# A change to a kernel

A Trainium2 kernel in raw Bass. Each change is traced through the code before it is run; then its result is given, and at the end why.

## The inputs

From the reference program:

~~~python
kernel_name = 'mk_gnn_resnorm_d2_gnn_r8_0943e0'
~~~

The reference program's inputs, by name, type and shape:

~~~text
x: float32 [12500, 64]
src: int32 [200000]
dst: int32 [200000]
edge_attr_32: float32 [200000, 32]
L0_gnn_u: float32 [1]
L0_gnn_W1f: float32 [96, 128]
L0_gnn_b1f: float32 [128]
L0_gnn_W2f: float32 [128, 64]
L0_gnn_b2f: float32 [64]
L0_gnn_W1p: float32 [96, 128]
L0_gnn_b1p: float32 [128]
L0_gnn_W2p: float32 [128, 64]
L0_gnn_b2p: float32 [64]
L0_gnn_Wc1: float32 [128, 128]
L0_gnn_bc1: float32 [128]
L0_gnn_Wc2: float32 [128, 64]
L0_gnn_bc2: float32 [64]
L1_gnn_Wl0: float32 [64, 64]
L1_gnn_bl0: float32 [64]
L1_gnn_Wr0: float32 [64, 64]
L1_gnn_Wl1: float32 [64, 64]
L1_gnn_bl1: float32 [64]
L1_gnn_Wr1: float32 [64, 64]
~~~

## The kernel

This version passes the check below. Parts that the changes do not touch are left out, as marked.

~~~python
from contextlib import ExitStack
import concourse.bass as bass
from concourse import mybir
F32 = mybir.dt.float32
I32 = mybir.dt.int32
ALU = mybir.AluOpType
ACT = mybir.ActivationFunctionType
AX_X = mybir.AxisListType.X
P = 128
N = 12500
E = 200000
D = 64
DE = 32
H = 128
TILES = 4
GROUP = TILES * P
GROUPS = -(-E // GROUP)
LAST = E - GROUP
OVERLAP = (GROUPS - 1) * GROUP - LAST
PAIRS = (GROUPS - 1) // 2
W = 64
NW = N + W
CH = 500
CP, CQ = 125, 4
CHUNKS = N // CH
# ... lines 26 to 41 stand in the diff
    h1 = nc.dram_tensor("h1", [N, D], F32).ap()
    ctx = ExitStack()
    with ctx:
        def sb(name, shape, dt=F32):
            return ctx.enter_context(nc.sbuf_tensor(name, shape, dt))
        stage = [ExitStack()]
        def tmp(name, shape, dt=F32):
            return stage[0].enter_context(nc.sbuf_tensor(name, shape, dt))
        stage_sems = []
        def tsem(name):
            stage_sems.append(stage[0].enter_context(nc.semaphore(name)))
            return stage_sems[-1]
# ... lines 54 to 65 left out
        def sem(name):
            return ctx.enter_context(nc.semaphore(name))
        bank = [ps(f"bank{i}", [P, 512]) for i in range(8)]
        acc = sb("acc", [P, NW])
        cnt = sb("cnt", [D, NW])
        ident = sb("ident", [P, P])
        mean = sb("mean", [D, D])
        triu = sb("triu", [P, P])
        ones = sb("ones", [P, D])
        window = sb("window", [P, W])
        window_i = sb("window_i", [P, W], I32)
# ... lines 77 to 84 stand in the diff
        b2pcol = sb("b2pcol", [D, 1])
        wc1 = sb("wc1", [2 * D, H])
        bc1col = sb("bc1col", [H, 1])
        wc2 = sb("wc2", [H, D])
        bc2col = sb("bc2col", [D, 1])
        wc2c = sb("wc2c", [H, D])
        xc = sb("xc", [D + 1, D])
        wlr = sb("wlr", [D, 2, 2 * D])
        wlT = sb("wlT", [D, 2, D])
        wrT = sb("wrT", [D + 1, 2, D])
        inv = sb("inv", [CP, CHUNKS, CQ])
        src_i = sb("src_i", [P, GROUPS, TILES], I32)
        rel0 = sb("rel0", [P, GROUPS, TILES])
        rel = sb("rel", [P, GROUPS, TILES])
        base0 = sb("base0", [1, GROUPS])
        base = sb("base", [1, GROUPS])
        base_i = sb("base_i", [1, GROUPS], I32)
# ... lines 102 to 120 stand in the diff
            (wrT[D:D + 1, 0, :], row(bl0)), (wrT[D:D + 1, 1, :], row(bl1)),
        ]
        def natural(t):
            return t.rearrange("k (p q) -> k q p", q=CQ)
        def slots(t):
            return t.rearrange("k (q p) -> k q p", q=CQ)
        src_g = tmp("src_g", [98, 4, GROUP], I32)
        dst_g = tmp("dst_g", [98, 4, GROUP], I32)
        src_f = src_g[:, :, :].bitcast(F32)
        dst_f = dst_g[:, :, :].bitcast(F32)
        low = tmp("low", [98, 4])
        high = tmp("high", [98, 4])
        span = tmp("span", [98, 4])
        spans = tmp("spans", [1, GROUPS])
        widest = tmp("widest", [1, 1])
        widest_i = tmp("widest_i", [1, 1], I32)
        more_i = tmp("more_i", [1, 1], I32)
        lastrows = LOADS[3]
# ... lines 139 to 158 stand in the diff
                def load_x(c):
                    if c >= NB:
                        sp.wait_ge(sA_t, c - NB + 1)
# ... lines 162 to 201 stand in the diff
                nc.gpsimd.memset(triu[:, :], 1.0).then_inc(s_iota, 1)
                nc.gpsimd.memset(ones[:, :], 1.0).then_inc(s_const, 1)
                nc.gpsimd.memset(mean[:, :], 1.0 / D).then_inc(s_const, 1)
                nc.gpsimd.memset(eps[:, :], EPS_LN).then_inc(s_const, 1)
                nc.gpsimd.iota(window_i[:, :], pattern=[[1, W]], base=0, channel_multiplier=0).then_inc(s_iota, 1)
                nc.gpsimd.iota(dump_i[:, :], pattern=[[0, 1]], base=N, channel_multiplier=1).then_inc(s_iota, 1)
                pool.wait_ge(s_iota, 4)
                nc.gpsimd.affine_select(out=ident[:, :], in_=ident[:, :], compare_op=ALU.not_equal, fill=1.0,
                                        base=0, pattern=[[-1, P]], channel_multiplier=1).then_inc(s_const, 1)
                nc.gpsimd.memset(zero[:, :], 0.0).then_inc(sA_zero, 1)
                nc.gpsimd.affine_select(out=triu[:, :], in_=triu[:, :], compare_op=ALU.is_ge, fill=0.0,
                                        base=0, pattern=[[1, P]], channel_multiplier=-1).then_inc(s_const, 1)
                nc.gpsimd.tensor_copy(window[:, :], window_i[:, :]).then_inc(s_const, 1)
                nc.gpsimd.tensor_copy(dump[:, :], dump_i[:, :]).then_inc(s_const, 1)
                pool.wait_ge(sA_zero, 1)
                for q in range(TILES):
# ... lines 218 to 269 stand in the diff
                                 ident[0:D, 0:D])
                pe.transpose(bank[6][0:D, 2 * H:3 * H], wc2[:, :], ident[:, :]).then_inc(s_wt, 1)
                pe.wait_ge(s_wtc, 1)
# ... lines 273 to 316 stand in the diff
                                      None, ALU.subtract).then_inc(s_rel, 1)
# ... lines 318 to 324 stand in the diff
                dve.wait_ge(s_float, 4)
                dve.wait_ge(s_const, 7)
# ... lines 327 to 356 stand in the diff
                dve.tensor_copy(widest_i[:, :], widest[:, :]).then_inc(s_row, 1)
                dve.wait_ge(s_row, 3)
                dve.tensor_single_scalar(more_i[:, :], widest_i[:, :], W.bit_length() - 1, ALU.logical_shift_right).then_inc(s_row, 1)
                dve.wait_ge(s_row, 4)
                dve.tensor_scalar(rounds_i[:, :], more_i[:, :], 1, None, ALU.add).then_inc(s_row, 1)
# ... lines 362 to 387 stand in the diff
            return edge_sems[-1]
        s_prep = esem("s_prep")
        s_wedge = esem("s_wedge")
        s_ea = [esem(f"s_ea{b}") for b in range(2)]
        s_win = [esem(f"s_win{b}") for b in range(2)]
        s_gat = [sem(f"s_gat{b}") for b in range(2)]
        s_sc = [sem(f"s_sc{q}") for q in range(TILES)]
        gathered = [16 * TILES * (PAIRS + 1), 16 * TILES * PAIRS]
# ... lines 396 to 401 stand in the diff
        s_eu = esem("s_eu")
        s_away = esem("s_away")
# ... lines 404 to 410 stand in the diff
        s_hf = esem("s_hf")
        s_hp = esem("s_hp")
        s_sb = esem("s_sb")
        s_R = esem("s_R")
        s_T = esem("s_T")
        s_F = esem("s_F")
        s_P = esem("s_P")
        s_M = esem("s_M")
        s_D = esem("s_D")
        s_S = esem("s_S")
        def over_groups(eng, step, first=0):
# ... lines 422 to 427 left out
        def final(g):
            return isinstance(g, int) and g == GROUPS - 1
        def windows(dve, done):
            dve.tensor_scalar(base_i[:, :], base[:, :], float(N), None, ALU.min).then_inc(done, 1)
        def next_windows(dve):
            dve.tensor_scalar(rel[:, :, :], rel[:, :, :], -float(W), None, ALU.add)
            dve.tensor_scalar(base[:, :], base[:, :], float(W), None, ALU.add)
        ea_main = ea[0:(GROUPS - 1) * GROUP, :].rearrange("(g p q) f -> g p q f", p=P, q=TILES)
        ea_last = ea[LAST:E, :].rearrange("(p q) f -> p q f", q=TILES)
        window_b = window[:, :].unsqueeze(1).to_broadcast([P, TILES, W])
        with nc.Fori(0, rounds) as r:
            with nc.Block() as block:
# ... lines 440 to 470 stand in the diff
                        if not (isinstance(g, int) and g == 0):
                            for q in range(TILES):
# ... lines 473 to 475 left out
                        pool.sem_inc(s_scdone, 1)
                        for q in range(TILES):
                            pool.indirect_dma_start(
                                out=future[q][:, :],
                                out_offset=bass.IndirectOffsetOnAxis(ap=sidx[:, b, q:q + 1], axis=0),
                                in_=sbuf[:, b, q, :], in_offset=None, compute_op=ALU.add).then_inc(s_sc[q], 16)
                    over_groups(pool, step)
                    for q in range(TILES):
# ... lines 484 to 489 stand in the diff
                    dve.wait_ge(s_prep, 3)
                    dve.scalar_tensor_tensor(out=inwin[:, :, :], in0=rel[:, :, :], scalar=float(W), in1=inwin[:, :, :],
                                             op0=ALU.is_lt, op1=ALU.mult).then_inc(s_prep, 1)
                    dve.wait_ge(s_prep, 4)
# ... lines 494 to 500 stand in the diff
                    def add_sums(g):
                        at = dve.value_load(base_i[0:1, g:g + 1] if isinstance(g, int)
                                            else base_i[0:1, bass.DynSlice(g, 1)], min_val=0, max_val=N)
                        if not (isinstance(g, int) and g == 0):
                            dve.wait_ge(s_acc, 2 * g)
                        dve.wait_ge(s_S, g + 1)
# ... lines 507 to 509 left out
                        dve.tensor_tensor(v, v, psS[0:D, W:2 * W], ALU.add).then_inc(s_acc, 1)
                    def step(g, pair, b, early):
                        if not final(g):
                            dve.tensor_copy(gidx[:, 1 - b, :], col(src_i, g + 1)).then_inc(s_gidx, 1)
                        if not early:
                            dve.wait_ge(s_R, g - 1)
# ... lines 516 to 522 stand in the diff
                        dve.tensor_scalar(away[:, b, :], skey[:, b, :], dump[:, 0:1], None, ALU.subtract).then_inc(s_away, 1)
                        if not early:
                            dve.wait_ge(s_D, g - 1)
                        dve.wait_ge(s_R, g + 1)
                        for q in range(TILES):
                            dve.scalar_tensor_tensor(out=equal[:, b, q, :], in0=psR[:, q * P:(q + 1) * P],
# ... lines 529 to 535 left out
                        dve.scalar_tensor_tensor(out=pick[:, b, :], in0=later[:, b, :], scalar=1.0, in1=away[:, b, :],
                                                 op0=ALU.is_equal, op1=ALU.mult).then_inc(s_pick, 1)
                        if not early:
                            dve.wait_ge(s_scdone, g)
                        dve.wait_ge(s_pick, g + 1)
# ... lines 541 to 557 stand in the diff
                @block.scalar
                def _(act):
                    def step(g, pair, b, early):
# ... lines 561 to 571 stand in the diff
                        act.copy(sbuf[:, b, :, :], psD[:, 0:TILES * D].rearrange("p (q d) -> p q d", q=TILES)).then_inc(s_sb, 1)
                    over_groups(act, step)
                @block.tensor
                def _(pe):
                    def sums(g, b):
                        if not (isinstance(g, int) and g == 0):
# ... lines 578 to 590 stand in the diff
                            pe.wait_ge(s_eu, 4 * g)
                        pe.wait_ge(s_sm, g + 1)
                        for q in range(TILES):
                            last = pe.transpose(psR[:, q * P:(q + 1) * P],
                                                skey[:, b, q:q + 1].to_broadcast([P, P]), ident[:, :])
                        last.then_inc(s_R, 1)
                        pe.wait_ge(s_ea[b], 16 * pair + 16)
                        if not first:
# ... lines 599 to 618 stand in the diff
                        pe.wait_ge(s_hf, g + 1)
                        for q in range(TILES):
                            last = pe.matmul(psM[:, q * D:(q + 1) * D], hidf[:, b, q * P:(q + 1) * P], w2f[:, :],
                                             start=True, stop=True)
                        last.then_inc(s_M, 1)
# ... lines 624 to 635 left out
        def stages(*works):
            for t in range(CHUNKS + len(works) - 1):
                for s in reversed(range(len(works))):
                    if works[s] and 0 <= t - s < CHUNKS:
                        works[s](t - s)
# ... lines 641 to 646 left out
        def chunk(t, c):
            return t[:, c * CH:(c + 1) * CH]
# ... lines 649 to 658 left out
        fsum, past, flow, hidc, xT_b, yc, sq, var, x1T_b, rows = buffers(
            "c", ("fsum", CP, CQ * D), ("past", D, CH), ("flow", 2 * D, CH), ("hidc", H, CH), ("xTb", D + 1, CH),
            ("yc", CP, CQ * D), ("sq", CP, CQ * D), ("var", CP, CQ), ("x1Tb", D, CH), ("rows", CP, CQ * D))
# ... lines 662 to 664 left out
        c_xT = [tsem(f"c_xT{b}") for b in range(NB)]
        c_stT = [tsem(f"c_stT{b}") for b in range(NB)]
        c_st = [tsem(f"c_st{b}") for b in range(NB)]
        psP, psFu, psH, psO, psTr, psC, psI = bank[0:7]
        with nc.Block() as block:
            @block.sync
            def _(sp):
                def load_futures(c):
                    if c >= NB:
                        sp.wait_ge(c_sum, c - NB + 1)
                    for k in range(TILES):
                        sp.dma_start(fut[:, c % NB, k, :], future_c[k][c]).then_inc(c_fut[c % NB], 16)
# ... lines 677 to 683 stand in the diff
                def store_T(c):
                    sp.wait_ge(c_x1T, c + 1)
                    sp.dma_start(x1T[c], x1T_b[:, c % NB, :]).then_inc(c_stT[c % NB], 16)
                stages(load_futures, None, load_x, None, None, None, None, store_rows, store_T)
                all_stored(sp, c_st)
                all_stored(sp, c_stT)
            @block.gpsimd
            def _(pool):
                def sum_tables(c):
                    b = c % NB
                    pool.wait_ge(c_fut[b], 16 * TILES * (c // NB + 1))
                    if c >= NB:
                        pool.wait_ge(c_F, c - NB + 1)
                    pool.tensor_tensor(fsum[:, b, :], fut[:, b, 0, :], fut[:, b, 1, :], ALU.add).then_inc(c_s1, 1)
                    pool.wait_ge(c_s1, c + 1)
# ... lines 699 to 705 stand in the diff
                def past_side(c):
# ... lines 707 to 709 left out
                    dve.wait_ge(c_P, c + 1)
                    dve.scalar_tensor_tensor(out=past[:, b, :], in0=chunk(cnt, c), scalar=b2pcol[:, 0:1],
                                             in1=psP[0:D, 0:CH], op0=ALU.mult, op1=ALU.add).then_inc(c_past, 1)
# ... lines 713 to 735 left out
                def normal(c):
# ... lines 737 to 742 left out
                    dve.wait_ge(c_rs, c + 1)
# ... lines 744 to 752 stand in the diff
                    if c >= NB:
                        act.wait_ge(c_H, c - NB + 1)
                    act.wait_ge(c_F, c + 1)
                    act.copy(natural(flow[D:2 * D, c % NB, :]), slots(psFu[0:D, 0:CH])).then_inc(c_fT, 1)
# ... lines 757 to 834 left out
        for layer in range(2):
# ... lines 836 to 845 left out
            t_gidx = lsem("gidx")
            t_open = lsem("open")
            t_oh = lsem("oh")
            t_S = lsem("S")
            t_acc = lsem("acc")
# ... lines 851 to 853 left out
                    def _(pool):
                        def step(g, pair, b, early):
                            pool.wait_ge(t_gidx, g + 1)
                            if not early:
                                pool.wait_ge(t_S, g - 1)
                            pool.sem_inc(t_open, 1)
                            for q in range(TILES):
                                pool.indirect_dma_start(
                                    out=gb1[:, b, q, :], out_offset=None, in_=frm[:, :],
                                    in_offset=bass.IndirectOffsetOnAxis(ap=gidx[:, b, q:q + 1], axis=0)).then_inc(t_gat[b], 16)
                        over_groups(pool, step)
# ... lines 865 to 891 left out
                    def _(pe):
                        def step(g, pair, b, early):
                            if not early:
                                pe.wait_ge(t_acc, g - 1)
                            pe.wait_ge(t_oh, g + 1)
                            pe.wait_ge(t_gat[b], r * gathered[b] + (64 * pair + 64))
                            pe.sem_inc(t_open, 1)
                            for q in range(TILES):
                                last = pe.matmul(bank[b][0:D, 0:W], gb1[:, b, q, :], oneh[:, b, q, :],
                                                 start=(q == 0), stop=(q == TILES - 1))
                            last.then_inc(t_S, 1)
                        over_groups(pe, step)
# ... lines 904 to 919 left out
            with nc.Block() as block:
                @block.sync
                def _(sp):
# ... lines 923 to 939 left out
                    if layer == 0:
                        stages(load_own, None, None, None, store_h, store_T)
                        all_stored(sp, u_stT)
# ... lines 943 to 948 stand in the diff
                        def residual(c):
                            b = c % NB
                            if c >= NB:
                                pool.wait_ge(u_yc, c - NB + 1)
                            pool.wait_ge(u_res[b], 16 * (c // NB + 1))
                            pool.wait_ge(u_rows, c + 1)
                            pool.tensor_tensor(y[:, b, :], rows[:, b, :], res[:, b, :], ALU.add).then_inc(u_y, 1)
                        def centre_y(c):
                            b = c % NB
                            if c >= NB:
                                pool.wait_ge(u_ysq, c - NB + 1)
                                pool.wait_ge(u_last, c - NB + 1)
                            pool.wait_ge(u_mean, c + 1)
                            pool.tensor_tensor(by_slot(yc[:, b, :]), by_slot(y[:, b, :]), per_node(tot[:, b, :]),
                                               ALU.subtract).then_inc(u_yc, 1)
                        stages(None, None, None, residual, centre_y)
                @block.vector
                def _(dve):
# ... lines 967 to 1007 left out
                    def normal(c):
# ... lines 1009 to 1015 left out
                        dve.tensor_tensor(by_slot(last_b[:, b, :]), by_slot(yc[:, b, :]), per_node(var[:, b, :]),
# ... lines 1017 to 1026 stand in the diff
                def _(act):
                    def square_h(c):
# ... lines 1029 to 1110 left out
~~~

## The check

Each version is built for the chip and then run in the instruction-level simulator with its race detector on. The run must end, and the outputs must be finite and agree with the reference within bounds. A version can fail by a data race, a semaphore race, a deadlock, NaN or inf, wrong values, a read of memory that it has not written, or a refusal by the build. The simulator fills memory that was never written with NaN and refuses most reads of bytes that still belong to an earlier tile. The race detector takes semaphore waits and drains, with what follows from them, as order. Queue order serves between TensorE's matmuls and transposes, except in the row-tile case below; on another engine it does not order a compute instruction's write after an earlier compute instruction's read, whatever the distance. It also counts as data races, when nothing orders them, two engines on one PSUM bank and 32-partition quadrant, reads included; two matmuls from different row tiles of one tiling mode into one bank and quadrant; and two Pool instructions in which different Q7 cores both read or both write the same 16 partitions, the cores being counted from each operand's start partition. A wait on an engine's compute instruction covers its earlier compute instructions. Most reads of SBUF or PSUM bytes last written under another tensor's name are refused, padding included.

## Change 1, to the kernel above

~~~diff
--- before.py
+++ after.py
@@ -26,16 +26,15 @@
 NB = 3
 ROWS = 12800
 ZCOLS = ROWS * D // P
+XFIRST = 6
 LOADS = [98, 98, 98, GROUPS - 3 * 98]
 EPS_LN = 1e-5
 EPS_NORM = 1e-12
 SLOPE = 0.01
 def build(nc, x, src, dst, ea, W1f, b1f, W2f, b2f, W1p, b1p, W2p, b2p, Wc1, bc1, Wc2, bc2,
           Wl0, bl0, Wr0, Wl1, bl1, Wr1, out):
-    Ap = nc.dram_tensor("Ap", [N, H], F32).ap()
-    Af = nc.dram_tensor("Af", [NW, H], F32).ap()
     future = [nc.dram_tensor(f"future{q}", [ROWS, D], F32).ap() for q in range(TILES)]
-    xT = nc.dram_tensor("xT", [CHUNKS, D, CH], F32).ap()
+    xT = nc.dram_tensor("xT", [D, NW], F32).ap()
     x1T = nc.dram_tensor("x1T", [CHUNKS, D, CH], F32).ap()
     h1T = nc.dram_tensor("h1T", [CHUNKS, D, CH], F32).ap()
     x1 = nc.dram_tensor("x1", [N, D], F32).ap()
@@ -77,8 +76,9 @@
         dump = sb("dump", [P, 1])
         dump_i = sb("dump_i", [P, 1], I32)
         eps = sb("eps", [P, 1])
-        w1x = sb("w1x", [D + 1, 2 * H])
-        w1pe = sb("w1pe", [DE, H])
+        w1px = sb("w1px", [D + 1, H])
+        w1fx = sb("w1fx", [D, H])
+        w1pe = sb("w1pe", [W + DE, H])
         w2f = sb("w2f", [H, D])
         w2p = sb("w2p", [H, D])
         b2frow = sb("b2frow", [P, D])
@@ -102,19 +102,15 @@
         gidx = sb("gidx", [P, 2, TILES], I32)
         rounds_i = sb("rounds_i", [1, 1], I32)
         s_const = sem("s_const")
-        s_first = sem("s_first")
         s_weights = sem("s_weights")
         s_iota = sem("s_iota")
         def row(v):
             return v.rearrange("(a n) -> a n", a=1)
         def col1(v):
             return v.rearrange("(n a) -> n a", a=1)
-        FIRST_WEIGHTS = [
-            (w1x[0:D, 0:H], W1p[0:D, :]), (w1x[0:D, H:2 * H], W1f[0:D, :]),
-            (w1x[D:D + 1, 0:H], row(b1p)), (w1x[D:D + 1, H:2 * H], row(b1f)),
-        ]
         WEIGHTS = [
-            (w1pe[:, :], W1p[D:D + DE, :]), (w2f[:, :], W2f), (w2p[:, :], W2p),
+            (w1px[0:D, :], W1p[0:D, :]), (w1px[D:D + 1, :], row(b1p)), (w1fx[:, :], W1f[0:D, :]),
+            (w1pe[W:W + DE, :], W1p[D:D + DE, :]), (w2f[:, :], W2f), (w2p[:, :], W2p),
             (b2frow[:, :], row(b2f).to_broadcast([P, D])), (b2pcol[:, :], col1(b2p)),
             (wc1[:, :], Wc1), (bc1col[:, :], col1(bc1)), (wc2[:, :], Wc2), (bc2col[:, :], col1(bc2)),
             (wlr[:, 0, 0:D], Wl0), (wlr[:, 0, D:2 * D], Wr0), (wlr[:, 1, 0:D], Wl1), (wlr[:, 1, D:2 * D], Wr1),
@@ -139,20 +135,16 @@
         parts = [(0, 98, 0, 3), (0, lastrows, 3, 4)]
         zero = tmp("zero", [P, ZCOLS // 2])
         xin = tmp("xin", [CP, NB, CQ * D])
-        chunkT = tmp("chunkT", [D + 1, NB, CH])
-        table = tmp("table", [CP, NB, CQ, 2 * H])
+        chunkT = tmp("chunkT", [D, NB, CH])
         centre = tmp("centre", [D, D])
         wc2T = tmp("wc2T", [D, H])
         x_c = x.rearrange("(c p q) d -> c p (q d)", p=CP, q=CQ)
-        Ap_c = Ap.rearrange("(c p q) h -> c p q h", p=CP, q=CQ)
-        Af_c = Af[0:N, :].rearrange("(c p q) h -> c p q h", p=CP, q=CQ)
         (s_float, s_ext, s_rel, s_turn, s_turned, s_rowt, s_row, s_clear, s_centre, s_wt, s_wtc, s_wc,
-         sA_zero, sA_t, sA_T, sA_h, sA_evac, sA_evad, sA_ones) = [tsem(f"set{i}") for i in range(19)]
+         sA_zero, sA_t, sA_T) = [tsem(f"set{i}") for i in range(15)]
         sA_zeroed = sem("sA_zeroed")
         s_idx = [tsem(f"s_idx{i}") for i in range(2)]
         sA_x = [tsem(f"sA_x{b}") for b in range(NB)]
         sA_xT = [sem(f"sA_xT{b}") for b in range(NB)]
-        sA_store = [sem(f"sA_store{b}") for b in range(NB)]
         with nc.Block() as block:
             @block.sync
             def _(sp):
@@ -162,40 +154,19 @@
                     sp.dma_start(xin[:, c % NB, :], x_c[c]).then_inc(sA_x[c % NB], 16)
                 def store_x(c):
                     sp.wait_ge(sA_T, c + 1)
-                    sp.dma_start(xT[c], chunkT[0:D, c % NB, :]).then_inc(sA_xT[c % NB], 16)
-                def store_tables(c):
-                    b = c % NB
-                    sp.wait_ge(sA_evac, c + 1)
-                    sp.wait_ge(sA_evad, c + 1)
-                    sp.dma_start(Ap_c[c], table[:, b, :, 0:H]).then_inc(sA_store[b], 16)
-                    sp.dma_start(Af_c[c], table[:, b, :, H:2 * H]).then_inc(sA_store[b], 16)
+                    sp.dma_start(xT[:, c * CH:(c + 1) * CH], chunkT[:, c % NB, :]).then_inc(sA_xT[c % NB], 16)
                 for c in range(NB):
                     load_x(c)
-                for to, frm in FIRST_WEIGHTS:
-                    sp.dma_start(to, frm).then_inc(s_first, 16)
-                for k, (a, to) in enumerate(((dst, dst_g), (src, src_g))):
-                    g0 = 0
-                    for c, size in enumerate(LOADS):
-                        full = size - (c == 3)
-                        sp.dma_start(to[0:full, c, :], a[g0 * GROUP:(g0 + full) * GROUP].rearrange(
-                            "(g e) -> g e", e=GROUP)).then_inc(s_idx[k], 16)
-                        g0 += size
-                    sp.dma_start(to[lastrows - 1:lastrows, 3, :],
-                                 a[LAST:E].rearrange("(g e) -> g e", e=GROUP)).then_inc(s_idx[k], 16)
-                for t in range(CHUNKS + 2):
+                for t in range(CHUNKS + 1):
                     if NB <= t + 2 < CHUNKS:
                         load_x(t + 2)
-                    if 1 <= t <= CHUNKS:
+                    if t >= 1:
                         store_x(t - 1)
-                    if t >= 2:
-                        store_tables(t - 2)
                     if t < len(WEIGHTS):
                         to, frm = WEIGHTS[t]
                         sp.dma_start(to, frm).then_inc(s_weights, 16)
                 for b in range(NB):
-                    n = len(range(b, CHUNKS, NB))
-                    sp.wait_ge(sA_store[b], 32 * n)
-                    sp.wait_ge(sA_xT[b], 16 * n)
+                    sp.wait_ge(sA_xT[b], 16 * len(range(b, CHUNKS, NB)))
             @block.gpsimd
             def _(pool):
                 nc.gpsimd.memset(ident[:, :], 0.0).then_inc(s_iota, 1)
@@ -218,52 +189,61 @@
                     half = future[q].rearrange("(h p r) d -> h p (r d)", h=2, p=P)
                     for h in range(2):
                         pool.dma_start(half[h], zero[:, :]).then_inc(sA_zeroed, 16)
-                pool.dma_start(Af[N:NW, :], zero[0:W, 0:H]).then_inc(sA_zeroed, 16)
+                pool.dma_start(xT[:, N:NW], zero[0:D, 0:W]).then_inc(sA_zeroed, 16)
                 nc.gpsimd.memset(acc[:, :], 0.0).then_inc(s_clear, 1)
                 nc.gpsimd.memset(cnt[:, :], 0.0).then_inc(s_clear, 1)
                 pool.wait_ge(sA_zeroed, 16 * (2 * TILES + 1))
             @block.scalar
             def _(act):
-                for t in range(CHUNKS + 1):
-                    if t >= 1:
-                        c = t - 1
-                        if c >= NB:
-                            act.wait_ge(sA_store[c % NB], 32 * (c // NB))
-                        act.wait_ge(sA_h, c + 1)
-                        act.copy(table[:, c % NB, 0:2, :], bank[2 + 2 * (c % 2)][0:CP, :].rearrange(
-                            "p (q n) -> p q n", q=2)).then_inc(sA_evac, 1)
-                    if t < CHUNKS:
-                        if t >= NB:
-                            act.wait_ge(sA_h, t - NB + 1)
-                            act.wait_ge(sA_xT[t % NB], 16 * (t // NB))
-                        act.wait_ge(sA_t, t + 1)
-                        act.copy(natural(chunkT[0:D, t % NB, :]), slots(bank[t % 2][0:D, 0:CH])).then_inc(sA_T, 1)
+                for k, (a, to) in enumerate(((dst, dst_g), (src, src_g))):
+                    g0 = 0
+                    for c, size in enumerate(LOADS):
+                        full = size - (c == 3)
+                        act.dma_start(to[0:full, c, :], a[g0 * GROUP:(g0 + full) * GROUP].rearrange(
+                            "(g e) -> g e", e=GROUP)).then_inc(s_idx[k], 16)
+                        g0 += size
+                    act.dma_start(to[lastrows - 1:lastrows, 3, :],
+                                  a[LAST:E].rearrange("(g e) -> g e", e=GROUP)).then_inc(s_idx[k], 16)
+                for c in range(CHUNKS):
+                    if c >= NB:
+                        act.wait_ge(sA_xT[c % NB], 16 * (c // NB))
+                    act.wait_ge(sA_t, c + 1)
+                    act.copy(natural(chunkT[:, c % NB, :]), slots(bank[c % 2][0:D, 0:CH])).then_inc(sA_T, 1)
             @block.tensor
             def _(pe):
+                def turn_x(c):
+                    pe.wait_ge(sA_x[c % NB], 16 * (c // NB + 1))
+                    if c >= 2:
+                        pe.wait_ge(sA_T, c - 1)
+                    for q in range(CQ):
+                        last = pe.transpose(bank[c % 2][0:D, q * CP:(q + 1) * CP],
+                                            xin[:, c % NB, q * D:(q + 1) * D], ident[0:CP, 0:CP])
+                    last.then_inc(sA_t, 1)
+                def turn_indices(k, frm, c):
+                    size = LOADS[c]
+                    if k >= 2:
+                        pe.wait_ge(s_turned, k - 1)
+                    v = frm[0:size, c, :].rearrange("g (p q) -> g q p", q=TILES)
+                    for q in range(TILES):
+                        last = pe.transpose(bank[2 + k % 2][:, q * size:(q + 1) * size], v[:, q, :],
+                                            ident[0:size, 0:size])
+                    last.then_inc(s_turn, 1)
                 pe.wait_ge(s_const, 7)
-                for t in range(CHUNKS + 1):
-                    if t < CHUNKS:
-                        pe.wait_ge(sA_x[t % NB], 16 * (t // NB + 1))
-                        if t >= 2:
-                            pe.wait_ge(sA_T, t - 1)
-                        for q in range(CQ):
-                            last = pe.transpose(bank[t % 2][0:D, q * CP:(q + 1) * CP],
-                                                xin[:, t % NB, q * D:(q + 1) * D], ident[0:CP, 0:CP])
-                        last.then_inc(sA_t, 1)
-                    if t >= 1:
-                        c = t - 1
-                        if c == 0:
-                            pe.wait_ge(sA_ones, 1)
-                            pe.wait_ge(s_first, 16 * len(FIRST_WEIGHTS))
-                        pe.wait_ge(sA_T, c + 1)
-                        if c >= 2:
-                            pe.wait_ge(sA_evac, c - 1)
-                            pe.wait_ge(sA_evad, c - 1)
-                        v = natural(chunkT[:, c % NB, :])
-                        for q in range(CQ):
-                            last = pe.matmul(bank[2 + 2 * (c % 2) + q // 2][0:CP, (q % 2) * 256:(q % 2) * 256 + 256],
-                                             v[:, q, :], w1x[:, :], start=True, stop=True)
-                        last.then_inc(sA_h, 1)
+                for c in range(XFIRST):
+                    turn_x(c)
+                pe.wait_ge(s_rel, 6)
+                pe.wait_ge(s_float, 4)
+                for k in range(8):
+                    turn_indices(k, (dst_f, src_f)[k % 2], k // 2)
+                    turn_x(XFIRST + k)
+                g0 = 0
+                for c, size in enumerate(LOADS):
+                    pe.transpose(bank[4][0:1, g0:g0 + size], low[0:size, c:c + 1], ident[0:size, 0:size])
+                    last = pe.transpose(bank[5][0:1, g0:g0 + size], span[0:size, c:c + 1], ident[0:size, 0:size])
+                    g0 += size
+                last.then_inc(s_rowt, 1)
+                for c in range(XFIRST + 8, CHUNKS):
+                    turn_x(c)
                 pe.wait_ge(s_weights, 16 * len(WEIGHTS))
                 for k in range(4):
                     pe.transpose(bank[6][0:D, k * D:(k + 1) * D], wlr[:, k // 2, (k % 2) * D:(k % 2 + 1) * D],
@@ -273,44 +253,15 @@
                 pe.wait_ge(s_centre, 1)
                 pe.matmul(bank[7][:, 0:D], wc2T[:, :], centre[:, :], start=True, stop=True)
                 pe.matmul(bank[7][0:1, D:2 * D], bc2col[:, :], centre[:, :], start=True, stop=True).then_inc(s_wc, 1)
-                pe.wait_ge(s_rel, 6)
-                k = 0
-                for c, size in enumerate(LOADS):
-                    for frm in (dst_f, src_f):
-                        if k >= 2:
-                            pe.wait_ge(s_turned, k - 1)
-                        v = frm[0:size, c, :].rearrange("g (p q) -> g q p", q=TILES)
-                        for q in range(TILES):
-                            last = pe.transpose(bank[k % 2][:, q * size:(q + 1) * size], v[:, q, :],
-                                                ident[0:size, 0:size])
-                        last.then_inc(s_turn, 1)
-                        k += 1
-                pe.wait_ge(sA_evac, CHUNKS)
-                pe.wait_ge(sA_evad, CHUNKS)
-                g0 = 0
-                for c, size in enumerate(LOADS):
-                    pe.transpose(bank[2][0:1, g0:g0 + size], low[0:size, c:c + 1], ident[0:size, 0:size])
-                    last = pe.transpose(bank[3][0:1, g0:g0 + size], span[0:size, c:c + 1], ident[0:size, 0:size])
-                    g0 += size
-                last.then_inc(s_rowt, 1)
             @block.vector
             def _(dve):
-                def table_half(c):
-                    if c >= NB:
-                        dve.wait_ge(sA_store[c % NB], 32 * (c // NB))
-                    dve.wait_ge(sA_h, c + 1)
-                    dve.tensor_copy(table[:, c % NB, 2:4, :], bank[3 + 2 * (c % 2)][0:CP, :].rearrange(
-                        "p (q n) -> p q n", q=2)).then_inc(sA_evad, 1)
-                dve.memset(chunkT[D:D + 1, :, :], 1.0).then_inc(sA_ones, 1)
                 dve.wait_ge(s_idx[0], 16 * 5)
                 for p0, p1, c0, c1 in parts:
                     dve.tensor_copy(dst_f[p0:p1, c0:c1, :], dst_g[p0:p1, c0:c1, :]).then_inc(s_float, 1)
-                table_half(0)
                 dve.wait_ge(s_float, 2)
                 for p0, p1, c0, c1 in parts:
                     dve.tensor_reduce(low[p0:p1, c0:c1], dst_f[p0:p1, c0:c1, :], AX_X, ALU.min).then_inc(s_ext, 1)
                     dve.tensor_reduce(high[p0:p1, c0:c1], dst_f[p0:p1, c0:c1, :], AX_X, ALU.max).then_inc(s_ext, 1)
-                table_half(1)
                 dve.wait_ge(s_ext, 4)
                 for c in range(4):
                     dve.tensor_scalar(dst_f[0:LOADS[c], c, :], dst_f[0:LOADS[c], c, :], low[0:LOADS[c], c:c + 1],
@@ -318,7 +269,6 @@
                 for p0, p1, c0, c1 in parts:
                     dve.tensor_tensor(span[p0:p1, c0:c1], high[p0:p1, c0:c1], low[p0:p1, c0:c1],
                                       ALU.subtract).then_inc(s_rel, 1)
-                table_half(2)
                 dve.wait_ge(s_idx[1], 16 * 5)
                 for p0, p1, c0, c1 in parts:
                     dve.tensor_copy(src_f[p0:p1, c0:c1, :], src_g[p0:p1, c0:c1, :]).then_inc(s_float, 1)
@@ -327,30 +277,20 @@
                 dve.tensor_tensor(centre[:, :], ident[0:D, 0:D], mean[:, :], ALU.subtract).then_inc(s_centre, 1)
                 dve.wait_ge(s_centre, 1)
                 dve.tensor_scalar(xc[0:D, :], centre[:, :], 2.0, None, ALU.mult)
-                for c in range(3, CHUNKS):
-                    table_half(c)
-                dve.wait_ge(s_wt, 1)
-                dve.tensor_copy(wc2T[:, :], bank[6][0:D, 2 * H:3 * H]).then_inc(s_wtc, 1)
-                turned = bank[6][0:D, 0:4 * D].rearrange("p (l a d) -> p l a d", l=2, a=2)
-                dve.tensor_copy(wlT[:, :, :], turned[:, :, 0, :])
-                dve.tensor_copy(wrT[0:D, :, :], turned[:, :, 1, :])
-                dve.wait_ge(s_wc, 1)
-                dve.tensor_copy(wc2c[:, :], bank[7][:, 0:D])
-                dve.tensor_copy(xc[D:D + 1, :], bank[7][0:1, D:2 * D])
                 k = 0
                 g0 = 0
                 for c, size in enumerate(LOADS):
                     for to in (rel0, src_i):
                         dve.wait_ge(s_turn, k + 1)
-                        t = bank[k % 2][:, 0:TILES * size].rearrange("p (q g) -> p q g", q=TILES)
+                        t = bank[2 + k % 2][:, 0:TILES * size].rearrange("p (q g) -> p q g", q=TILES)
                         dve.tensor_copy(to[:, g0:g0 + size, :].rearrange("p g q -> p q g"), t).then_inc(s_turned, 1)
                         k += 1
                     g0 += size
                 dve.wait_ge(s_turned, 8)
                 dve.memset(rel0[0:OVERLAP // TILES, GROUPS - 1, :], -1.0e6).then_inc(s_turned, 1)
                 dve.wait_ge(s_rowt, 1)
-                dve.tensor_copy(base0[:, :], bank[2][0:1, 0:GROUPS]).then_inc(s_turned, 1)
-                dve.tensor_copy(spans[:, :], bank[3][0:1, 0:GROUPS]).then_inc(s_row, 1)
+                dve.tensor_copy(base0[:, :], bank[4][0:1, 0:GROUPS]).then_inc(s_turned, 1)
+                dve.tensor_copy(spans[:, :], bank[5][0:1, 0:GROUPS]).then_inc(s_row, 1)
                 dve.wait_ge(s_row, 1)
                 dve.tensor_reduce(widest[:, :], spans[:, :], AX_X, ALU.max).then_inc(s_row, 1)
                 dve.wait_ge(s_row, 2)
@@ -362,26 +302,36 @@
                 dve.wait_ge(s_turned, 10)
                 dve.tensor_copy(rel[:, :, :], rel0[:, :, :])
                 dve.tensor_copy(base[:, :], base0[:, :])
+                dve.wait_ge(s_wt, 1)
+                dve.tensor_copy(wc2T[:, :], bank[6][0:D, 2 * H:3 * H]).then_inc(s_wtc, 1)
+                turned = bank[6][0:D, 0:4 * D].rearrange("p (l a d) -> p l a d", l=2, a=2)
+                dve.tensor_copy(wlT[:, :, :], turned[:, :, 0, :])
+                dve.tensor_copy(wrT[0:D, :, :], turned[:, :, 1, :])
+                dve.wait_ge(s_wc, 1)
+                dve.tensor_copy(wc2c[:, :], bank[7][:, 0:D])
+                dve.tensor_copy(xc[D:D + 1, :], bank[7][0:1, D:2 * D])
         next_stage()
         rounds = nc.values_load(rounds_i[0:1, 0:1], min_val=1, max_val=N // W + 1)
         srcm = tmp("srcm", [P, GROUPS, TILES])
         inwin = tmp("inwin", [P, GROUPS, TILES])
-        comb = tmp("comb", [P, 2, TILES, DE + W])
-        wwin = tmp("wwin", [DE + W, 2, H])
-        gbuf = tmp("gbuf", [P, 2, TILES, H])
+        comb = tmp("comb", [P, 2, TILES, W + DE])
+        xwin = tmp("xwin", [D, 2, W])
+        wwin = tmp("wwin", [W + DE + 1, 2, H])
+        gbuf = tmp("gbuf", [P, 2, TILES, D])
+        srcT = tmp("srcT", [D + 1, 2, GROUP])
         skey = tmp("skey", [P, 2, TILES])
         equal = tmp("equal", [P, 2, TILES, P])
         later = tmp("later", [P, 2, TILES])
         away = tmp("away", [P, 2, TILES])
         pick = tmp("pick", [P, 2, TILES])
         sidx = tmp("sidx", [P, 2, TILES], I32)
-        featT = tmp("featT", [DE + W, 2, GROUP])
+        featT = tmp("featT", [W + DE + 1, 2, GROUP])
         hidf = tmp("hidf", [H, 2, GROUP])
         msg = tmp("msg", [P, 2, TILES, D])
         sbuf = tmp("sbuf", [P, 2, TILES, D])
-        pre = tmp("pre", [P, 2, GROUP])
         hidp = tmp("hidp", [P, 2, GROUP])
-        psR, psT, psF, psP, psM, psD, psS = bank[0:7]
+        psR, psT, psF, psP, psM, psD, psS, psX = bank
+        psW = psM[0:W, TILES * D:TILES * D + H]
         edge_sems = []
         def esem(name):
             edge_sems.append(stage[0].enter_context(nc.semaphore(name)))
@@ -396,6 +346,8 @@
         added = 16 * GROUPS
         s_open = esem("s_open")
         s_scdone = esem("s_scdone")
+        s_pe_open = esem("s_pe_open")
+        s_sp_open = esem("s_sp_open")
         s_gidx = esem("s_gidx")
         s_sm = esem("s_sm")
         s_oh = esem("s_oh")
@@ -404,7 +356,12 @@
         s_pick = esem("s_pick")
         s_sidx = esem("s_sidx")
         s_msb = esem("s_msb")
-        s_pre = esem("s_pre")
+        s_ones = esem("s_ones")
+        s_W = esem("s_W")
+        s_wwin = esem("s_wwin")
+        s_X = esem("s_X")
+        s_srcT = esem("s_srcT")
+        s_pslope = esem("s_pslope")
         s_acc = esem("s_acc")
         s_stk = esem("s_stk")
         s_slope = esem("s_slope")
@@ -440,31 +397,35 @@
                 @block.sync
                 def _(sp):
                     for b in range(2):
-                        sp.dma_start(wwin[0:DE, b, :], W1f[D:D + DE, :]).then_inc(s_wedge, 16)
+                        sp.dma_start(wwin[W:W + DE, b, :], W1f[D:D + DE, :]).then_inc(s_wedge, 16)
+                        sp.dma_start(wwin[W + DE:W + DE + 1, b, :], row(b1f)).then_inc(s_wedge, 16)
                     sp.wait_ge(s_prep, 4)
                     def step(g, pair, b, early):
                         if not early:
                             sp.wait_ge(s_T, g - 1)
-                        sp.dma_start(comb[:, b, :, 0:DE], ea_last if final(g) else ea_main[g]).then_inc(s_ea[b], 16)
-                        row = sp.value_load(base_i[0:1, g:g + 1] if isinstance(g, int)
+                        sp.dma_start(comb[:, b, :, W:W + DE], ea_last if final(g) else ea_main[g]).then_inc(s_ea[b], 16)
+                        at = sp.value_load(base_i[0:1, g:g + 1] if isinstance(g, int)
                                             else base_i[0:1, bass.DynSlice(g, 1)], min_val=0, max_val=N)
                         if not early:
-                            sp.wait_ge(s_F, g - 1)
-                        sp.dma_start(wwin[DE:DE + W, b, :], Af[bass.DynSlice(row, W), :]).then_inc(s_win[b], 16)
+                            sp.wait_ge(s_W, g - 1)
+                        sp.sem_inc(s_sp_open, 1)
+                        sp.dma_start(xwin[:, b, :], xT[:, bass.DynSlice(at, W)]).then_inc(s_win[b], 16)
                     over_groups(sp, step)
                 @block.gpsimd
                 def _(pool):
                     def gathers(b):
                         for q in range(TILES):
                             pool.indirect_dma_start(
-                                out=gbuf[:, b, q, :], out_offset=None, in_=Ap[:, :],
+                                out=gbuf[:, b, q, :], out_offset=None, in_=x[:, :],
                                 in_offset=bass.IndirectOffsetOnAxis(ap=gidx[:, b, q:q + 1], axis=0)).then_inc(s_gat[b], 16)
+                    pool.memset(featT[W + DE:W + DE + 1, :, :], 1.0).then_inc(s_ones, 1)
+                    pool.memset(srcT[D:D + 1, :, :], 1.0).then_inc(s_ones, 1)
                     pool.wait_ge(s_gidx, 1)
                     gathers(0)
                     def step(g, pair, b, early):
                         if not final(g):
                             if not (isinstance(g, int) and g == 0):
-                                pool.wait_ge(s_pre, g)
+                                pool.wait_ge(s_X, g)
                             pool.wait_ge(s_gidx, g + 2)
                             pool.sem_inc(s_open, 1)
                             gathers(1 - b)
@@ -484,6 +445,7 @@
                         pool.wait_ge(s_sc[q], r * added + added)
                 @block.vector
                 def _(dve):
+                    dve.tensor_copy(gidx[:, 0, :], src_i[:, 0, :]).then_inc(s_gidx, 1)
                     windows(dve, s_prep)
                     dve.tensor_single_scalar(inwin[:, :, :], rel[:, :, :], 0.0, ALU.is_ge).then_inc(s_prep, 1)
                     dve.tensor_scalar(srcm[:, :, :], src_i[:, :, :], dump[:, 0:1], None, ALU.subtract).then_inc(s_prep, 1)
@@ -494,7 +456,6 @@
                     dve.tensor_tensor(srcm[:, :, :], srcm[:, :, :], inwin[:, :, :], ALU.mult).then_inc(s_prep, 1)
                     dve.wait_ge(s_prep, 5)
                     dve.tensor_scalar(srcm[:, :, :], srcm[:, :, :], dump[:, 0:1], None, ALU.add).then_inc(s_prep, 1)
-                    dve.tensor_copy(gidx[:, 0, :], src_i[:, 0, :]).then_inc(s_gidx, 1)
                     dve.wait_ge(s_prep, 6)
                     def col(t, g):
                         return t[:, g, :] if isinstance(g, int) else t[:, bass.DynSlice(g, 1), :].rearrange("p a q -> p (a q)")
@@ -516,7 +477,7 @@
                         dve.tensor_copy(skey[:, b, :], col(srcm, g)).then_inc(s_sm, 1)
                         if not early:
                             dve.wait_ge(s_S, g - 1)
-                        dve.tensor_tensor(comb[:, b, :, DE:DE + W], window_b,
+                        dve.tensor_tensor(comb[:, b, :, 0:W], window_b,
                                           col(rel, g).unsqueeze(2).to_broadcast([P, TILES, W]),
                                           ALU.is_equal).then_inc(s_oh, 1)
                         dve.wait_ge(s_sm, g + 1)
@@ -541,17 +502,12 @@
                         dve.tensor_scalar(sidx[:, b, :], pick[:, b, :], dump[:, 0:1], None, ALU.add).then_inc(s_sidx, 1)
                         dve.wait_ge(s_slope, g + 1)
                         dve.tensor_tensor(hidf[:, b, :], hidf[:, b, :], psF[:, :], ALU.max).then_inc(s_hf, 1)
-                        dve.wait_ge(s_gat[b], r * gathered[b] + (64 * pair + 64))
-                        dve.wait_ge(s_P, g + 1)
-                        dve.tensor_tensor(pre[:, b, :], psP[:, :], gbuf[:, b, :, :].rearrange("p q h -> p (q h)"),
-                                          ALU.add).then_inc(s_pre, 1)
                         dve.wait_ge(s_M, g + 1)
                         dve.tensor_tensor(msg[:, b, :, :], psM[:, 0:TILES * D].rearrange("p (q d) -> p q d", q=TILES),
                                           b2frow[:, :].unsqueeze(1).to_broadcast([P, TILES, D]),
                                           ALU.add).then_inc(s_msb, 1)
-                        dve.wait_ge(s_pre, g + 1)
-                        dve.scalar_tensor_tensor(out=hidp[:, b, :], in0=pre[:, b, :], scalar=SLOPE, in1=pre[:, b, :],
-                                                 op0=ALU.mult, op1=ALU.max).then_inc(s_hp, 1)
+                        dve.wait_ge(s_pslope, g + 1)
+                        dve.tensor_tensor(hidp[:, b, :], hidp[:, b, :], psP[:, :], ALU.max).then_inc(s_hp, 1)
                     over_groups(dve, step)
                     add_sums(GROUPS - 1)
                     next_windows(dve)
@@ -561,11 +517,19 @@
                         if not early:
                             act.wait_ge(s_P, g - 1)
                         act.wait_ge(s_T, g + 1)
-                        act.copy(featT[:, b, :], psT[0:DE + W, :]).then_inc(s_stk, 1)
+                        act.copy(featT[0:W + DE, b, :], psT[0:W + DE, :]).then_inc(s_stk, 1)
+                        act.wait_ge(s_W, g + 1)
+                        act.copy(wwin[0:W, b, :], psW).then_inc(s_wwin, 1)
+                        act.wait_ge(s_X, g + 1)
+                        act.copy(srcT[0:D, b, :], psX[0:D, :]).then_inc(s_srcT, 1)
                         if not early:
                             act.wait_ge(s_M, g - 1)
                         act.wait_ge(s_F, g + 1)
                         act.activation(hidf[:, b, :], psF[:, :], ACT.Copy, scale=SLOPE).then_inc(s_slope, 1)
+                        if not early:
+                            act.wait_ge(s_S, g - 1)
+                        act.wait_ge(s_P, g + 1)
+                        act.activation(hidp[:, b, :], psP[:, :], ACT.Copy, scale=SLOPE).then_inc(s_pslope, 1)
                         if not early:
                             act.wait_ge(s_scdone, g)
                         act.wait_ge(s_D, g + 1)
@@ -578,13 +542,14 @@
                             pe.wait_ge(s_acc, 2 * g)
                         pe.wait_ge(s_hp, g + 1)
                         for q in range(TILES):
-                            pe.matmul(psS[:, 0:W], hidp[:, b, q * P:(q + 1) * P], comb[:, b, q, DE:DE + W],
+                            pe.matmul(psS[:, 0:W], hidp[:, b, q * P:(q + 1) * P], comb[:, b, q, 0:W],
                                       start=(q == 0), stop=(q == TILES - 1))
                         for q in range(TILES):
-                            last = pe.matmul(psS[0:D, W:2 * W], ones[:, :], comb[:, b, q, DE:DE + W],
+                            last = pe.matmul(psS[0:D, W:2 * W], ones[:, :], comb[:, b, q, 0:W],
                                              start=(q == 0), stop=(q == TILES - 1))
                         last.then_inc(s_S, 1)
-                    pe.wait_ge(s_wedge, 32)
+                    pe.wait_ge(s_wedge, 64)
+                    pe.wait_ge(s_ones, 2)
                     def step(g, pair, b, early):
                         first = isinstance(g, int) and g == 0
                         if not first:
@@ -599,20 +564,34 @@
                             pe.wait_ge(s_stk, g)
                         pe.wait_ge(s_oh, g + 1)
                         for q in range(TILES):
-                            last = pe.transpose(psT[0:DE + W, q * P:(q + 1) * P], comb[:, b, q, :], ident[:, :])
+                            last = pe.transpose(psT[0:W + DE, q * P:(q + 1) * P], comb[:, b, q, :], ident[:, :])
                         last.then_inc(s_T, 1)
                         if not first:
                             sums(g - 1, 1 - b)
                         pe.wait_ge(s_win[b], 16 * pair + 16)
                         if not first:
+                            pe.wait_ge(s_wwin, g)
+                        pe.sem_inc(s_pe_open, 1)
+                        pe.matmul(psW, xwin[:, b, :], w1fx[:, :], start=True, stop=True).then_inc(s_W, 1)
+                        pe.wait_ge(s_gat[b], r * gathered[b] + (64 * pair + 64))
+                        if not first:
+                            pe.wait_ge(s_srcT, g)
+                        pe.sem_inc(s_pe_open, 1)
+                        for q in range(TILES):
+                            last = pe.transpose(psX[0:D, q * P:(q + 1) * P], gbuf[:, b, q, :], ident[:, :])
+                        last.then_inc(s_X, 1)
+                        if not first:
                             pe.wait_ge(s_hf, g)
+                        pe.wait_ge(s_wwin, g + 1)
                         pe.wait_ge(s_stk, g + 1)
                         pe.matmul(psF[:, :], wwin[:, b, :], featT[:, b, :], start=True, stop=True).then_inc(s_F, 1)
                         if not first:
-                            pe.wait_ge(s_pre, g)
+                            pe.wait_ge(s_hp, g)
+                        pe.wait_ge(s_srcT, g + 1)
                         for q in range(TILES):
-                            last = pe.matmul(psP[:, q * H:(q + 1) * H], featT[0:DE, b, q * P:(q + 1) * P], w1pe[:, :],
-                                             start=True, stop=True)
+                            tile = slice(q * P, (q + 1) * P)
+                            pe.matmul(psP[:, tile], featT[W:W + DE, b, tile], w1pe[W:W + DE, :], start=True, stop=False)
+                            last = pe.matmul(psP[:, tile], srcT[:, b, tile], w1px[:, :], start=False, stop=True)
                         last.then_inc(s_P, 1)
                         if not first:
                             pe.wait_ge(s_msb, g)
@@ -677,7 +656,7 @@
                 def load_x(c):
                     if c >= NB:
                         sp.wait_ge(c_O, c - NB + 1)
-                    sp.dma_start(xT_b[0:D, c % NB, :], xT[c]).then_inc(c_xT[c % NB], 16)
+                    sp.dma_start(xT_b[0:D, c % NB, :], xT[:, c * CH:(c + 1) * CH]).then_inc(c_xT[c % NB], 16)
                 def store_rows(c):
                     sp.wait_ge(c_rows, c + 1)
                     sp.dma_start(x1_c[c], rows[:, c % NB, :]).then_inc(c_st[c % NB], 16)
@@ -699,7 +678,13 @@
                     pool.tensor_tensor(fsum[:, b, :], fsum[:, b, :], fut[:, b, 2, :], ALU.add).then_inc(c_s2, 1)
                     pool.wait_ge(c_s2, c + 1)
                     pool.tensor_tensor(fsum[:, b, :], fsum[:, b, :], fut[:, b, 3, :], ALU.add).then_inc(c_sum, 1)
-                stages(None, sum_tables)
+                def clear_sums(c):
+                    pool.wait_ge(c_P, c + 1)
+                    pool.memset(chunk(acc[0:D, :], c), 0.0)
+                pool.memset(acc[0:D, N:NW], 0.0)
+                pool.tensor_copy(rel[:, :, :], rel0[:, :, :])
+                pool.tensor_copy(base[:, :], base0[:, :])
+                stages(None, sum_tables, None, clear_sums)
             @block.vector
             def _(dve):
                 dve.memset(xT_b[D:D + 1, :, :], 1.0).then_inc(c_ones, 1)
@@ -744,9 +729,6 @@
                     dve.tensor_tensor(by_slot(rows[:, b, :]), by_slot(yc[:, b, :]), per_node(var[:, b, :]),
                                       ALU.mult).then_inc(c_rows, 1)
                 stages(None, past_side, past_mean, leaky, None, variance, normal)
-                dve.memset(acc[0:D, :], 0.0)
-                dve.tensor_copy(rel[:, :, :], rel0[:, :, :])
-                dve.tensor_copy(base[:, :], base0[:, :])
             @block.scalar
             def _(act):
                 def future_side(c):
@@ -943,6 +925,16 @@
                     else:
                         stages(load_own, None, load_residual, None, None, None, None, store_out)
                     all_stored(sp, u_st)
+                if layer == 0:
+                    @block.gpsimd
+                    def _(pool):
+                        def clear_sums(c):
+                            pool.wait_ge(u_A, c + 1)
+                            pool.memset(chunk(acc[0:D, :], c), 0.0)
+                        pool.memset(acc[0:D, N:NW], 0.0)
+                        pool.tensor_copy(rel[:, :, :], rel0[:, :, :])
+                        pool.tensor_copy(base[:, :], base0[:, :])
+                        stages(None, None, clear_sums)
                 if layer == 1:
                     @block.gpsimd
                     def _(pool):
@@ -1017,10 +1009,6 @@
                                           ALU.mult).then_inc(u_last, 1)
                     if layer == 0:
                         stages(None, combine, length, unit)
-                        dve.wait_ge(u_A, CHUNKS)
-                        dve.memset(acc[0:D, :], 0.0)
-                        dve.tensor_copy(rel[:, :, :], rel0[:, :, :])
-                        dve.tensor_copy(base[:, :], base0[:, :])
                     else:
                         stages(None, combine, length, unit, mean_y, variance, normal)
                 @block.scalar
~~~

### Trace

1. Hunks in order.
   - DRAM: `Ap` and `Af` go; `xT` becomes `[D, NW]`.
   - Weights: `w1x` splits into `w1px` [65,128] and `w1fx` [64,128]; `w1pe` moves to partitions 64..95; `s_first` goes.
   - Setup sync: table stores go, and index loads move to the ACT queue.
   - Setup Pool: zeroes `xT[:, N:NW]`.
   - Setup ACT, PE and DVE: table work goes; index turns use banks 2 and 3, row turns banks 4 and 5.
   - Edge tensors: `xwin`, `srcT` new, `pre` gone, `gbuf` halved, `featT`/`wwin` 97 rows, `psX` = bank 7, `psW` inside bank 4; eight new semaphores.
   - Edge sync, Pool, DVE, ACT, PE: x is gathered raw, and window rows are computed on chip.
   - Combine block and layer 0 update: clears and `rel`/`base` resets move to Pool.

2. Setup counts. The unpacking names 12 + 3 = 15 semaphores, matching `range(15)`. GROUPS = 391 and LOADS = 98, 98, 98, 97. Each index input has 4 full loads plus one row = 5 DMAs, so `16 * 5` is the whole total on each `s_idx[k]`. WEIGHTS has 18 entries and t runs 0..25, so all are issued before PE needs `16 * len(WEIGHTS)`. Pool zero DMAs number 8 + 1 = 9, which the last wait covers; `zero[0:D, 0:W]` lies in a [128, 3200] tile whose memset is awaited through `sA_zero`.

3. Can setup deadlock? PE turns x chunks 0..5, then waits `s_rel` 6 (4 subtractions + 2 spans) and `s_float` 4. DVE reaches those with only `s_idx`, `s_ext` and `s_float`. ACT issues the index DMAs first, waiting for nothing. Chunk 5 needs `sA_x[2]` 32: sync issues load 5 at t = 3 after `sA_t` 3, with store 1 before it needing `sA_T` 2. At k = 0 the turn goes to bank 2, then chunk 6; at k = 2 it waits `s_turned` 1, the release of bank 2; k = 7 uses bank 3 and chunk 13. Chunks 14..24 follow, 25 in all. DVE reads `bank[2 + k % 2]` in the same dst, src order. No cycle appears.

4. Late setup. The row turns fill columns 0..390 of banks 4 and 5, below 512. `low` precedes `span` on DVE, so `s_rel` 6 covers it. `s_turned` reaches 8 + 1 + 1 = 10 before `rel`. DVE now handles `s_wt` after the row work, and PE reaches `s_wt` only after `s_rowt`, which agrees. ACT's rewrite of `chunkT` slot 0 at c = 3 waits `sA_xT[0]` 16, after store 0; the PE read that used to need `sA_h` is gone.

5. Window data. `xT[:, bass.DynSlice(at, W)]` with `at` up to 12500 ends at 12564 = NW, so it is in bounds. Columns below N come from the chunk stores, awaited by sync; the rest from Pool's DMA. The store shape is [64,500] on both sides. `xwin[:, b]` is overwritten at g after `s_W` g-1, which means W(g-2) has finished. `row(b1f)` still names the helper.

6. Values and operands. `psW` = xwin.T @ w1fx is [64,128]. ACT puts it in `wwin` rows 0..63; rows 64..95 hold the edge weights and row 96 the bias. `featT` has one-hot columns in rows 0..63, ea in 64..95 and ones in 96. This matches. `s_wedge` receives 4 DMAs = 64, and `s_ones` 2; PE waits for both. The single-partition memsets start at 96 and 64. Their bytes are disjoint from ACT's `[0:W + DE]` and `[0:D]` writes.

7. Past side: `featT[W:W + DE]` and `w1pe[W:W + DE]` both start at 64 with K = 32; `srcT` and `w1px` both start at 0 with K = 65. The second adds with `start=False`. Each tile's pair ends before the next tile's `start=True` clears the bank's bits; data are kept. Is this two row tiles in one bank? K = 32 at row 64 is the 32-row mode, K = 65 uses the whole-array row mode, so they are not different row tiles of one mode. Every K = 32 matmul into `psP` sits at row 64. The accumulation stands under the stated check.

8. `psW` shares bank 4 with `psM`. Could PE write `psW` for g while DVE reads `psM` for g-1? PE waits `s_wwin` g only, but `sums(g - 1, 1 - b)` came earlier with `pe.wait_ge(s_hp, g + 1)`, that is count g. DVE's `msg` addition of g-1 precedes the `hidp` maximum of g-1, so that wait covers it. At g = 0 there is no reader; at g = 390 the same count 390 holds. In the other direction, ACT's read of `psW` ends before `pe.wait_ge(s_wwin, g + 1)`, which precedes F, P and M. ACT and DVE reads of the bank are separated by the same two points.

9. Other PSUM. `psX` is rewritten after `s_srcT` g. `psP` is read by ACT, then by DVE after `s_pslope` g+1, and PE rewrites after `s_hp` g. `psF` keeps the slope, then hf order. No bank has two engines at once.

10. Removed DVE wait on `s_gat`. DVE at g overwrites gidx slot 1-b, last read by gather g-1. At g-1 DVE waited `s_pslope` g, from ACT after `s_P` g, from PE after its `s_gat` wait for g-1. The order survives transitively. `gbuf[:, 1 - b]` is refilled after `s_X` g. For g = 389 (b = 1, pair 194), PE waits r*gathered + 12480 = 195*64; for g = 390, 12544 = 196*64, the whole b = 0 share.

11. SBUF reuse. ACT writes `srcT[b]` at g after X(g), queued behind P(g-2). `wwin[b]` is written after W(g), behind F(g-2). `hidp[b]` waits `s_S` g-1, so sums(g-2) are done. `featT` waits `s_P` g-1. For g = 0 and 1 no reader exists.

12. Deadlock in the edge loop: PE order is R, T, sums(g-1), W, X, F, P, M, D; ACT's is T, W, X, F, P, D; DVE's is slope, M, pslope. PE X(g) needs gather g, from Pool step g-1 after X(g-2). The orders agree, with nothing pointing forward.

13. Pool clears. `clear_sums(c)` follows `c_P` c+1, and in layer 0 `u_A` c+1. Columns N:NW are cleared at once. The acc readers are in left-out lines; the old DVE clears rested on the same `c_P` and `u_A` counters, now taken per chunk. In the combine block Pool at tick t clears t-3 before summing t-1; sums up to t-2 exist by then, enough for P(t-3) unless PE's hidden order is unusually deep. Copies of `rel` and `base` have no printed rival in those blocks.

14. Space: the edge stage loses 2048 B of gbuf and 4096 B of pre, and gains 512 + 4096 B, so it shrinks.

15. Weighing. No fault was found. The riskiest new access is `psW` in `psM`'s bank, closed by the `s_hp` wait inside `sums`; next come the mixed-mode accumulation in `psP` and the Pool clears, whose readers are unprinted. The forecast is that the version will pass.

Verdict before the run: it passes the check (chance of passing: 80 in 100).

### Result

The version passed the check.

## Why change 1 passed

A near version failed with a data race:

~~~text
RaceCondition: Single-core race (core 0)
READ(src_g) without proper synchronization with prior op WRITE(src_g) that updates s_idx1 to 16, but this READ only waited on s_idx1 >= 0. The prior op is SDMA packets on HWDGE queue of Activation (qActDynamicHW) engines 0,1,2,3,4,5,6,7,8,9,10,11,12,13 (#5 on engine 0).
Prior Instruction I-207 : ACT DMACopy out=[dt.int32@src_g_set:[[2048, 98], [1, 512]]] in=[dt.int32@in_src_dram_set:[[512, 98], [1, 512]]] queue=qActDynamicHW mode=Copy oob_is_err=True cce_op=AluOpType.bypass single_packet=False ant_dge_precooked=True  update:S[s_idx1]+=16
[cut]
~~~

From that version to this one:

~~~diff
--- before.py
+++ after.py
@@ -233,4 +233,5 @@
                     turn_x(c)
                 pe.wait_ge(s_rel, 6)
+                pe.wait_ge(s_float, 4)
                 for k in range(8):
                     turn_indices(k, (dst_f, src_f)[k % 2], k // 2)
~~~

The change moves PE's index turns ahead of the weight work. The easiest break is PE reading `src_f`, the bitcast of `src_g`, too early. `s_rel` cannot cover this: its 6 increments are 4 subtractions and 2 spans, all on destination indices. DVE issues them before `dve.wait_ge(s_idx[1], 16 * 5)` and the two source conversions. Those conversions raise `s_float` from 2 to 4, so `pe.wait_ge(s_float, 4)` orders PE after the conversions and, through DVE's wait, after all five source loads.

The near version differs by that line alone. Its message reports a read of `src_g` that "only waited on s_idx1 >= 0" against ACT's DMA write. The reader is cut off; it is likely the transpose of `turn_indices(1, ...)`, the first that takes `src_f`.

In the kernel before the change the same `pe.wait_ge(s_rel, 6)` stood after `pe.wait_ge(s_centre, 1)`. DVE raised `s_centre` only after its own `dve.wait_ge(s_float, 4)`, so PE was covered indirectly.

The deciding rule comes from the check and the message: a read needs a chain of waits or drains reaching its producer. The DMA skill page agrees that only the full completion count means that the data landed.

The trace in hindsight. The forecast was right. Step 3 decided most here: it quotes PE's waits on `s_rel` 6 and `s_float` 4 and counts `s_rel` as 4 subtractions plus 2 spans. But it uses them only to rule out deadlock. It never asks what orders PE's read of `src_f` after the conversions, so the risk that the near version exposes was closed by no argument. Step 15 ranks `psW` in the bank of `psM` highest instead; its closing wait through `s_hp` is sound. Step 13 rested on left-out readers of `acc`. The pass settles that doubt, and the mixed row sizes in `psP` of step 7, for the simulator only; neither was run on a chip.

To carry over. When a consumer's block is moved earlier, list the orderings it had only through waits that stood before it, and check that a wait, direct or through a chain, now covers each buffer it reads, here source indices as well as destination ones.
